# A change to a kernel

A Trainium2 kernel in raw Bass. Each change is traced through the code before it is run; then its result is given, and at the end why.

## The inputs

From the reference program:

~~~python
kernel_name = 'mk_hybrid_d1_jaxref_r8_5d40c2'
~~~

The reference program's inputs, by name, type and shape:

~~~text
L0_attn_a_x: float32 [16, 512, 128]
L0_attn_a_wq: float32 [128, 128]
L0_attn_a_wk: float32 [128, 128]
L0_attn_a_wv: float32 [128, 128]
L0_attn_a_wo: float32 [128, 128]
L0_attn_a_gn_w: float32 [128]
L0_attn_a_gn_b: float32 [128]
L0_attn_b_omega: float32 [128]
L0_attn_b_log_gamma: float32 [128]
L0_attn_b_dt: float32 []
L0_attn_b_W_psi: float32 [256, 128]
L0_attn_b_b_psi: float32 [256]
L0_attn_b_W_phi: float32 [256, 128]
L0_attn_b_b_phi: float32 [256]
L0_attn_b_W_gate: float32 [128, 128]
L0_attn_b_b_gate: float32 [128]
L0_ffn_ln1_w: float32 [128]
L0_ffn_ln1_b: float32 [128]
L0_ffn_ln2_w: float32 [128]
L0_ffn_ln2_b: float32 [128]
L0_ffn_w_qkv: float32 [128, 384]
L0_ffn_b_qkv: float32 [384]
L0_ffn_w_o: float32 [128, 128]
L0_ffn_b_o: float32 [128]
L0_ffn_w_gate: float32 [128, 8]
L0_ffn_w1: float32 [8, 128, 512]
L0_ffn_b1: float32 [8, 512]
L0_ffn_w2: float32 [8, 512, 128]
L0_ffn_b2: float32 [8, 128]
~~~

## The kernel

This version passes the check below. Parts that the changes do not touch are left out, as marked.

~~~python
from contextlib import ExitStack
import numpy as np
import concourse.bass as bass
from concourse import mybir
F32 = mybir.dt.float32
F32R = mybir.dt.float32r
I32 = mybir.dt.int32
U32 = mybir.dt.uint32
ALU = mybir.AluOpType
ACT = mybir.ActivationFunctionType
AX_X = mybir.AxisListType.X
B, T, C = 16, 512, 128
P = 128
TT = T // P
NH = 16
DH = C // NH
G = 4
NG = NH // G
# ... lines 19 to 21 left out
NE, NHID = 8, 512
HC = NHID // P
# ... lines 24 to 35 left out
def shape_constants():
    lo, hi = np.log(np.float32(1.0 - 0.999)), np.log(np.float32(1.0 - 0.9))
    gammas = (1.0 - np.exp(np.linspace(float(lo), float(hi), NH).astype(np.float32))).astype(np.float32)
# ... lines 39 to 55 left out
    return {
# ... lines 57 to 63 left out
        "c_experts": np.tile(np.arange(NE, dtype=np.float32), (P, TT)),
# ... lines 65 to 68 left out
        self.sem, self.per = sem, per
    def at(self, run, k):
        return run * self.per + k
def build(nc, a, out):
    with ExitStack() as ctx:
# ... lines 74 to 82 left out
        experts = sb("experts", [P, TT, NE])
# ... lines 84 to 93 left out
        w_gate = sb("w_gate", [P, NE])
        w1_hi = sb("w1_hi", [P, NE, NHID], F32R)
        w1_lo = sb("w1_lo", [P, NE, NHID], F32R)
        b1 = sb("b1", [P, NE * HC])
        w2 = sb("w2", [P, NE * HC, P])
        b2 = sb("b2", [NE, P])
# ... lines 100 to 112 left out
        with nc.sbuf_tensor("qk_hi", [P, 2, T], F32R) as qk_hi, nc.sbuf_tensor("qk_lo", [P, 2, T], F32R) as qk_lo:
# ... lines 114 to 116 left out
        val = sb("val", [P, TT * NH * (DH + 1) + HR])
        val_heads = val[:, 0:TT * NH * (DH + 1)].rearrange("p (t h r) -> p t h r", t=TT, h=NH)
        Qs = sb("Qs", [P, NG, T], F32R)
        Km = sb("Km", [P, NH, T], F32R)
# ... lines 121 to 123 left out
        qk_f = head_out[:, 0:2, :]
# ... lines 125 to 127 left out
        stat = sb("stat", [P, 8, 6])
        mv = sb("mv", [P, 8, 2])
        small = sb("small", [P, 8, 8])
        gn = sb("gn", [P, 6, NG])
        zn = probs[:, 0, 0, :].rearrange("p (t c) -> p t c", t=TT)
        hid = sb("hid", [P, 2, HC, T])
        tn = hid[:, 1, 2, :].rearrange("p (t c) -> p t c", t=TT)
        tT = hid[:, 1, 3, :]
# ... lines 136 to 138 left out
        t_hi = sb("t_hi", [P, T], F32R)
        t_lo = sb("t_lo", [P, T], F32R)
        logits = sb("logits", [P, TT, NE])
# ... lines 142 to 145 left out
        hot = sb("hot", [P, 2, TT, NE])
        we = sb("we", [P, TT, NE])
        weT = sb("weT", [NE, T])
# ... lines 149 to 155 left out
        sig = qk_f[:, 0, :]
        phi = probs[:, 0, 0:2, :].rearrange("p a t -> p (a t)").rearrange("p (t e) -> p t e", t=TT)
        Hn = probs[:, 1, 0:2, :].rearrange("p a (t c) -> p a t c", t=TT)
        bank = [ctx.enter_context(nc.psum_tensor(f"bank{i}", [P, T], F32)) for i in range(8)]
# ... lines 160 to 164 left out
        O_BANK, H_BANK = 5, 6
# ... lines 166 to 173 left out
        def signal(name, per):
            s = sem(name)
            sems.append(s)
            signals[name] = Signal(s, per)
            return signals[name]
        x_in = [sem("x_in"), sem("x1_in")]
        sems.extend(x_in)
        stored_it = sem("stored_it")
        sems.append(stored_it)
        vec_step = sem("vec_step")
        sems.append(vec_step)
        normed = signal("normed", 1)
        normT = signal("normT", 1)
# ... lines 187 to 193 stand in the diff
        k_kept = signal("k_kept", NG)
        k_kept_v = signal("k_kept_v", 0)
        r_scores = signal("r_scores", 3 * NH)
        r_diag = signal("r_diag", NH)
        r_rest = signal("r_rest", 2 * NH)
        r_summed = signal("r_summed", NG)
        r_kept = signal("r_kept", NG)
        gn_local = signal("gn_local", 2)
        gn_mean = signal("gn_mean", 2)
        gn_done = signal("gn_done", NG)
        r_out = signal("r_out", 1)
        a_scores = signal("a_scores", NH * TT)
        a_max = signal("a_max", NH * TT)
        a_qm = signal("a_qm", NG)
        a_qm_kept = signal("a_qm_kept", NG)
        a_scoresT = signal("a_scoresT", NH * TT)
        a_exp = signal("a_exp", NH * TT)
        a_pv = signal("a_pv", NG * TT)
        a_kept = signal("a_kept", NG)
        a_outT = signal("a_outT", NG)
        a_ctx = signal("a_ctx", NG)
# ... lines 215 to 226 stand in the diff
        m_gap_exp = signal("m_gap_exp", 1)
        m_we = signal("m_we", 1)
        m_weT = signal("m_weT", 1)
        m_weT_kept = signal("m_weT_kept", 1)
        m_bias = signal("m_bias", 1)
        m_hid = signal("m_hid", NE * HC)
        m_gelu = signal("m_gelu", NE * HC)
        m_out = signal("m_out", NE)
        m_acc = signal("m_acc", NE + 1)
        s_normed = signal("s_normed", 1)
        s_normT = signal("s_normT", 1)
        s_aT = signal("s_aT", 1)
        s_proj = signal("s_proj", 3)
# ... lines 240 to 244 left out
        with nc.Block() as block:
            loads = []
            @block.sync
            def _(sp):
                def load(dst, src):
                    loads.append(1)
                    sp.dma_start(dst, src).then_inc(loaded, 16)
                load(ident[:], a["c_identity"])
                load(hid[:, 0, :, :].rearrange("p c t -> p (c t)"), a["c_spread"])
                load(probs[:, :, :, :].rearrange("p a g t -> p (a g) t")[:, 0:NE, :],
                     a["L0_ffn_w1"].rearrange("e d h -> d e h"))
                load(qk_decay[:, 0, :], a["c_q_decay"])
                load(qk_decay[:, 1, :], a["c_k_decay"])
                load(causal[:], a["c_causal"])
                load(average[:], a["c_average"])
                load(ones_row[:], a["c_ones_row"])
                load(experts[:].rearrange("p t e -> p (t e)"), a["c_experts"])
                load(h[:, 0].rearrange("p t c -> p (t c)"), a["c_time"])
                for i, n in enumerate(("wq", "wk", "wv")):
                    load(w_ret[:, i, :], a["L0_attn_a_" + n])
                load(w_qkv[:].rearrange("p a n -> p (a n)"), a["L0_ffn_w_qkv"])
                for i in range(2):
                    load(b_qk[:, i:i + 1], a["L0_ffn_b_qkv"][C * i:C * (i + 1)].rearrange("(p o) -> p o", o=1))
                load(b_v[:], a["L0_ffn_b_qkv"][2 * C:3 * C].partition_broadcast(P))
                load(b_o[:], a["L0_ffn_b_o"].partition_broadcast(P))
                load(b_phi[:], a["L0_attn_b_b_phi"].partition_broadcast(P))
                load(w_o[:], a["L0_ffn_w_o"])
                for i, n in enumerate(("ln1_w", "ln1_b", "ln2_w", "ln2_b")):
                    load(ln_wb[:, i:i + 1], a["L0_ffn_" + n].rearrange("(p o) -> p o", o=1))
                load(w_gate[:], a["L0_ffn_w_gate"])
                load(b1[:], a["L0_ffn_b1"])
                load(w2[:], a["L0_ffn_w2"].rearrange("e (c p) n -> p (e c) n", p=P))
                load(b2[:], a["L0_ffn_b2"])
                load(w_psi[:], a["L0_attn_b_W_psi"])
                load(w_sgate[:], a["L0_attn_b_W_gate"])
                load(w_phi[:], a["L0_attn_b_W_phi"])
                load(b_psi[:], a["L0_attn_b_b_psi"])
                load(small[:, 0, 0:1], a["L0_attn_b_b_gate"].rearrange("(p o) -> p o", o=1))
                load(small[:, 1, 0:1], a["L0_attn_b_omega"].rearrange("(p o) -> p o", o=1))
                load(small[:, 2, 0:1], a["L0_attn_b_log_gamma"].rearrange("(p o) -> p o", o=1))
                load(small[:, 3, 0:1], a["L0_attn_b_dt"].partition_broadcast(P))
                sp.wait_ge(setup_step, 1)
                for g in range(G):
                    rows = slice(HR * g, HR * g + DH)
                    load(wo_ret[rows, :, :],
                         a["L0_attn_a_wo"].rearrange("(t g d) n -> g d t n", g=G, d=DH)[g])
                    load(gn_w[rows, :], a["L0_attn_a_gn_w"][g])
                    load(gn_b[rows, :], a["L0_attn_a_gn_b"][g])
                sp.wait_ge(loaded, 16 * len(loads))
            n_loads = len(loads)
            @block.vector
            def _(dve):
                done = [0]
                def link(ins):
                    done[0] += 1
                    ins.then_inc(setup_step, 1)
                    dve.wait_ge(setup_step, done[0])
# ... lines 302 to 312 left out
                w1_f = probs[:, :, :, :].rearrange("p a g t -> p (a g) t")[:, 0:NE, :]
                link(dve.tensor_copy(w1_hi[:], w1_f))
                link(dve.tensor_tensor(w1_lo[:], w1_f, w1_hi[:].bitcast(F32), ALU.subtract))
                dve.tensor_scalar(nb_sgate[:], small[:, 0, 0:1], -1.0, None, ALU.mult)
                link(dve.tensor_scalar(small[:, 4, 0:1], small[:, 3, 0:1], -1.0, None, ALU.mult))
                link(dve.tensor_tensor(small[:, 4, 0:1], small[:, 4, 0:1], small[:, 3, 0:1], ALU.max))
                ang, turns, red = h[:, 0].rearrange("p t c -> p (t c)"), aT[:], tT
                link(dve.tensor_scalar(ang, ang, small[:, 1, 0:1], small[:, 4, 0:1], ALU.mult, ALU.mult))
# ... lines 321 to 329 left out
                y, e, f = small[:, 6, 0:1], small[:, 6, 1:2], small[:, 6, 2:3]
                link(dve.tensor_tensor(y, small[:, 5, 0:1], small[:, 4, 0:1], ALU.mult))
# ... lines 332 to 337 left out
                for _ in range(8):
# ... lines 339 to 341 left out
                link(dve.tensor_scalar(rate[:], rate[:], e, None, ALU.add))
            @block.scalar
            def _(act):
                act.wait_ge(loaded, 16 * n_loads)
                act.activation(small[:, 5, 0:1], small[:, 2, 0:1], ACT.Exp).then_inc(setup_act, 1)
                act.wait_ge(setup_step, 14)
                act.activation(sin_t[:], tT, ACT.Sin).then_inc(setup_act, 1)
                act.activation(cos_t[:], tT, ACT.Sin, scale=0.5).then_inc(setup_act, 1)
        FRONT_OF_RET = (0, 2)
        FRONT_OF_ATT = (1, 3, 4, 5)
        def keys_before(m):
            return sum(NG if k in FRONT_OF_RET else 1 for k in range(m))
        def keys_shared(m, t):
# ... lines 355 to 370 stand in the diff
            cells = CELLS[other] + CELLS["att"]
            assert sum(counts) == CELLS["moe"]
            return counts + [0] * (cells - len(counts))
        def interleave(lane1, lane2, window, first):
            for count in beside(window):
                next(lane1)
                if moe_of(window, first):
                    for _ in range(count):
                        next(lane2)
        def both_lanes(stage, moe, first):
            for window in range(len(WINDOWS)):
                lane1 = (cell for kind, n in WINDOWS[window] for cell in stage(kind, n))
                m = moe_of(window, first)
                interleave(lane1, moe(*m) if m else iter(()), window, first)
        def newton_rsqrt(dve, link, v, tmp1, y):
            link(dve.tensor_scalar(y.bitcast(I32), v.bitcast(I32), 1, None, ALU.logical_shift_right))
            link(dve.tensor_scalar(y.bitcast(I32), y.bitcast(I32), -1.0, RSQRT_MAGIC, ALU.mult, ALU.add))
            for _ in range(3):
                link(dve.tensor_tensor(tmp1, y, y, ALU.mult))
                link(dve.scalar_tensor_tensor(tmp1, tmp1, 0.5, v, ALU.mult, ALU.mult))
                link(dve.scalar_tensor_tensor(y, tmp1, -1.5, y, ALU.add, ALU.mult))
        def layer_norm(dve, link, dst, src, st, means, tiny, dst2=None):
            for t in range(TT):
                last = dve.bn_stats(st[:, t, :], src[:, t, :])
            link(last)
            for t in range(TT):
                last = dve.bn_aggr(means[:, t, :], st[:, t, :])
            link(last)
            n = 2 * TT if dst2 is not None else TT
            v, tmp1, y = tiny[:, 0, 0:n], tiny[:, 1, 0:n], tiny[:, 2, 0:n]
            last = dve.tensor_scalar(v[:, 0:TT], means[:, 0:TT, 1], EPS, None, ALU.add)
            if dst2 is not None:
# ... lines 403 to 413 stand in the diff
                    last = pe.transpose(dst[:, t * P:(t + 1) * P], src[:, t, :], ident[:])
                return last
            def heads_kept(m, n_groups):
                pe.wait_ge(q_kept.sem, q_kept.at(m, n_groups))
                pe.wait_ge(k_kept.sem, k_kept.at(m, n_groups))
                pe.wait_ge(k_kept_v.sem, keys_before(m) + (n_groups if m in FRONT_OF_RET else 1))
            def spread_heads(m, t):
                behind = t - (2 if m in FRONT_OF_RET else 1)
                if behind >= 0:
                    heads_kept(m, behind + 1)
                for side in range(2):
                    dst = bank[spread_bank(m, t, side)]
                    pe.matmul(dst[:], spread[:, 2 * side, t, :], qk_hi[:, side, :], start=True, stop=False)
                    pe.matmul(dst[:], spread[:, 2 * side + 1, t, :], qk_lo[:, side, :],
                              start=False, stop=True).then_inc(spread_ready.sem, 1)
            def front(m, w):
                yield
                pe.wait_ge(normed.sem, normed.at(m, 1))
# ... lines 432 to 437 stand in the diff
                    last = pe.matmul(bank[3][:, t * P:(t + 1) * P], aT[:, t * P:(t + 1) * P],
# ... lines 439 to 445 stand in the diff
                at = (kt * NH + head) * (DH + 1)
                return val[:, at:at + HR]
            def retention(n):
                m = FRONT_OF_RET[n]
                yield from front(m, w_ret)
                for t in range(1, NG):
                    spread_heads(m, t)
                    yield
                pe.wait_ge(v_ready.sem, v_ready.at(m, 1))
                heads_kept(m, NG)
                def scores_bank(u):
                    back = u - R_BANKS
                    if back >= 0:
# ... lines 459 to 463 left out
                def head_scores(head):
                    def product(dst, kt, queries):
                        return pe.matmul(dst, Km[:, head, P * kt:P * (kt + 1)], Qs[:, head // G, queries],
                                         start=True, stop=True)
                    dst = scores_bank(3 * head)
                    for kt in range(TT):
                        last = product(dst[:, P * kt:P * (kt + 1)], kt, slice(P * kt, P * (kt + 1)))
                    last.then_inc(r_scores.sem, 1)
                    dst = scores_bank(3 * head + 1)
                    product(dst[:, 0:T - P], 0, slice(P, T)).then_inc(r_scores.sem, 1)
                    dst = scores_bank(3 * head + 2)
                    product(dst[:, 0:2 * P], 1, slice(2 * P, T))
                    product(dst[:, 2 * P:3 * P], 2, slice(3 * P, T)).then_inc(r_scores.sem, 1)
# ... lines 477 to 494 left out
                for head in range(NH):
# ... lines 496 to 503 left out
                pe.matmul(bank[0][:, 0:2 * NG], average[:], mv[:, 0:NG, :].rearrange("p t s -> p (t s)"),
# ... lines 505 to 517 left out
            def attention(n):
                m = FRONT_OF_ATT[n]
# ... lines 520 to 526 left out
                def queries_with_max(t):
# ... lines 528 to 530 left out
                    pe.matmul(bank[QM_BANK][:], spread[:, 0, t, :], qk_hi[:, 0, :], start=True, stop=False)
                    pe.matmul(bank[QM_BANK][:], spread[:, 1, t, :], qk_lo[:, 0, :], start=False, stop=False)
# ... lines 533 to 564 left out
                if moe_of(n, first):
                    pe.wait_ge(m_acc.sem, m_acc.at(moe_of(n, first)[0], NE + 1))
# ... lines 567 to 571 left out
                for step in range(NG * TT):
# ... lines 573 to 575 left out
                    for g in range(G):
# ... lines 577 to 581 left out
                        if step + LEAD < NH:
# ... lines 583 to 592 left out
                yield
                pe.wait_ge(a_ctx.sem, a_ctx.at(n, NG))
                transposes(bank[0], ctxt).then_inc(a_ctxT.sem, 1)
                yield
                pe.wait_ge(a_ctxT_kept.sem, a_ctxT_kept.at(n, 1))
                for tt in range(TT):
                    last = pe.matmul(bank[1][:, P * tt:P * (tt + 1)], ctxT[:, P * tt:P * (tt + 1)],
                                     w_o[:], start=True, stop=True)
                last.then_inc(a_proj.sem, 1)
                yield
            def scan(n):
                yield
                pe.wait_ge(s_normed.sem, s_normed.at(n, 1))
# ... lines 606 to 611 stand in the diff
                              start=True, stop=True).then_inc(s_proj.sem, 1)
                yield
                pe.wait_ge(s_u.sem, s_u.at(n, 2))
                for tt in range(TT):
                    last = pe.matmul(bank[1 + tt // 2][:, 2 * P * (tt % 2):2 * P * (tt % 2 + 1)],
                                     aT[:, P * tt:P * (tt + 1)], w_phi[:], start=True, stop=True)
                last.then_inc(s_phi.sem, 1)
                yield
                yield
                yield
                for i in range(2):
                    pe.wait_ge(s_h.sem, s_h.at(n, i + 1))
                    for tt in range(TT):
                        last = pe.transpose(bank[3 + i][:, P * tt:P * (tt + 1)],
                                            U[i][:, P * tt:P * (tt + 1)], ident[:])
                    last.then_inc(s_hT.sem, 1)
                yield
# ... lines 629 to 634 stand in the diff
                yield
                pe.wait_ge(m_tT.sem, m_tT.at(r, 1))
                for tt in range(TT):
                    last = pe.matmul(bank[O_BANK][:, NE * tt:NE * (tt + 1)], tT[:, P * tt:P * (tt + 1)],
# ... lines 639 to 644 stand in the diff
                    last = pe.transpose(bank[O_BANK][0:NE, P * tt:P * (tt + 1)], we[:, tt, :], ident[:])
                last.then_inc(m_weT.sem, 1)
                yield
                pe.wait_ge(m_weT_kept.sem, m_weT_kept.at(r, 1))
                for tt in range(TT):
# ... lines 650 to 656 stand in the diff
                        pe.wait_ge(m_gelu.sem, m_gelu.at(r, HC * (e + 1)))
                        pe.wait_ge(m_acc.sem, m_acc.at(r, e + 1))
                    for tt in range(TT // 2 * half, TT // 2 * (half + 1)):
                        for c in range(HC):
                            last = pe.matmul(bank[O_BANK][:, P * tt:P * (tt + 1)],
                                             hid[:, e % 2, c, P * tt:P * (tt + 1)],
# ... lines 663 to 684 stand in the diff
            if only_moe:
                for _ in experts_stage(*only_moe):
                    pass
            else:
                both_lanes(lambda kind, n: {"ret": retention, "att": attention, "scan": scan}[kind](n),
                           experts_stage, first)
        def scalar_program(act, first, only_moe=None):
            def keep_heads(m, t):
                act.wait_ge(spread_ready.sem, spread_ready.at(m, 2 * t + 1))
                act.copy(Qs[:, t, :], bank[spread_bank(m, t, 0)][:]).then_inc(q_kept.sem, 1)
                act.wait_ge(spread_ready.sem, spread_ready.at(m, 2 * t + 2))
                for g in range(0, G // 2 if keys_shared(m, t) else G):
                    rows = slice(HR * g, HR * (g + 1))
# ... lines 698 to 700 left out
            def front(m, n):
                yield
                act.wait_ge(normT.sem, normT.at(m, 1))
                if m in FRONT_OF_RET:
# ... lines 705 to 709 left out
                if m not in FRONT_OF_RET:
                    for i in range(2):
                        act.wait_ge(qkv_ready.sem, qkv_ready.at(m, i + 1))
                        act.activation(qk_f[:, i, :], bank[1 + i][:], ACT.Identity,
# ... lines 714 to 717 left out
            def retention(n):
                m = FRONT_OF_RET[n]
# ... lines 720 to 726 left out
                for head in range(NH):
# ... lines 728 to 743 left out
            def attention(n):
                m = FRONT_OF_ATT[n]
# ... lines 746 to 778 left out
            def scan(n):
                yield
                act.wait_ge(s_normT.sem, s_normT.at(n, 1))
                act.copy(aT[:], bank[0][:]).then_inc(s_aT.sem, 1)
                yield
                act.wait_ge(s_proj.sem, s_proj.at(n, 1))
                act.activation(sig, bank[3][:], ACT.Exp, bias=nb_sgate[:], scale=-1.0).then_inc(s_gexp.sem, 1)
                yield
                for _ in range(6):
                    yield
            def experts_stage(r, s, layer):
                yield
                act.wait_ge(m_normT.sem, m_normT.at(r, 1))
                act.activation(tT, bank[O_BANK][:], ACT.Identity,
                               bias=ln_wb[:, 3:4], scale=ln_wb[:, 2:3]).then_inc(m_tT.sem, 1)
                yield
# ... lines 795 to 803 stand in the diff
                        act.wait_ge(m_hid.sem, m_hid.at(r, i + 1))
                        if c == 0 and e >= 2:
                            act.wait_ge(m_out.sem, m_out.at(r, e - 1))
# ... lines 807 to 815 stand in the diff
                for _ in experts_stage(*only_moe):
                    pass
            else:
                both_lanes(lambda kind, n: {"ret": retention, "att": attention, "scan": scan}[kind](n),
                           experts_stage, first)
        def vector_program(dve, first, only_moe=None):
            steps = [0]
            def link(ins):
                steps[0] += 1
                ins.then_inc(vec_step, 1)
                dve.wait_ge(vec_step, steps[0])
            def keep_keys(m, t):
                dve.wait_ge(spread_ready.sem, spread_ready.at(m, 2 * t + 2))
                for g in range(G // 2, G):
                    rows = slice(HR * g, HR * (g + 1))
                    last = dve.tensor_scalar(Km[rows, G * t + g, :], bank[spread_bank(m, t, 1)][rows, :],
                                             ones_row[rows, :], None, ALU.add)
                last.then_inc(k_kept_v.sem, 1)
            def norm_ahead(window):
                kind, s = WINDOWS[window][0]
                if kind == "ret":
                    dve.wait_ge(x_in[s], 16)
                else:
                    dve.wait_ge(m_acc.sem, m_acc.at(moe_of(1 + s, first)[0], NE + 1))
                done = normed if kind == "ret" else s_normed
# ... lines 841 to 847 stand in the diff
                yield
                for i in range(2):
                    if m in FRONT_OF_RET:
                        dve.wait_ge(qkv_ready.sem, qkv_ready.at(m, i + 1))
# ... lines 852 to 860 stand in the diff
                    dve.tensor_copy(val_heads[:, :, :, 0:DH], src).then_inc(v_ready.sem, 1)
                else:
                    for t in range(TT):
                        last = dve.tensor_tensor(val_heads[:, t, :, 0:DH], src[:, t],
                                                 b_v[:].rearrange("p (h d) -> p h d", h=NH), ALU.add)
                    last.then_inc(v_ready.sem, 1)
                yield
                keep_keys(m, 0)
                yield
            def retention(n):
                m = FRONT_OF_RET[n]
                yield from front(m, n)
                for t in range(1, NG):
                    keep_keys(m, t)
                    yield
                for head in range(NH):
                    t, g = head // G, head % G
                    if g == 0 and t >= 2:
                        dve.wait_ge(r_kept.sem, r_kept.at(n, t - 1))
                        dve.bn_stats(stat[:, t - 2, :], head_out[:, t - 2, :])
# ... lines 881 to 886 left out
                for t in (NG - 2, NG - 1):
                    dve.wait_ge(r_kept.sem, r_kept.at(n, t + 1))
                    last = dve.bn_stats(stat[:, t, :], head_out[:, t, :])
                link(last)
                yield
                for t in range(NG):
                    last = dve.bn_aggr(mv[:, t, :], stat[:, t, :])
# ... lines 894 to 897 left out
                link(dve.tensor_tensor(gn[:, 2, :], mv[:, 0:NG, 0], gn[:, 0, :], ALU.subtract))
# ... lines 899 to 901 left out
                v = small[:, 0, 0:NG]
                link(dve.scalar_tensor_tensor(v, gn[:, 1, :], EPS, bank[1][:, 0:NG], ALU.add, ALU.add))
                newton_rsqrt(dve, link, v, small[:, 1, 0:NG], gn[:, 3, :])
                link(dve.tensor_tensor(gn[:, 4, :], gn[:, 3, :], gn_w[:], ALU.mult))
                link(dve.tensor_tensor(small[:, 0, 0:NG], gn[:, 0, :], gn[:, 4, :], ALU.mult))
                link(dve.tensor_tensor(gn[:, 5, :], gn_b[:], small[:, 0, 0:NG], ALU.subtract))
# ... lines 908 to 915 left out
            def attention(n):
                m, s = FRONT_OF_ATT[n], n % 2
# ... lines 918 to 928 left out
                def normalise(t):
# ... lines 930 to 936 left out
                    dst = ctxt[:, :, C // NG * t:C // NG * (t + 1)].rearrange("p q (g d) -> p q g d", g=G)
                    dve.tensor_tensor(dst, src[:, :, :, 0:DH], rden[:].unsqueeze(3).broadcast_to([P, TT, G, DH]),
# ... lines 939 to 942 left out
                for step in range(NG * TT):
                    t, kt = step // TT, step % TT
                    if step + LEAD < NH:
# ... lines 946 to 948 left out
                    if step + LEAD == NH and n + 1 < len(WINDOWS):
# ... lines 950 to 956 left out
                dve.tensor_tensor(hf, bank[1][:], hf, ALU.add).then_inc(a_h.sem, 1)
                yield
            def scan(n):
# ... lines 960 to 976 left out
                link(dve.tensor_tensor(rot[1], W[0], W[1], ALU.subtract))
# ... lines 978 to 985 left out
                dve.tensor_tensor(U[0], tmp[0], tmp[1], ALU.subtract).then_inc(s_h.sem, 1)
# ... lines 987 to 995 left out
                for i in range(2):
                    for t in range(TT):
                        last = dve.bn_stats(stat[:, TT * i + t, :], bank[3 + i][:, P * t:P * (t + 1)])
                link(last)
                for j in range(2 * TT):
                    last = dve.bn_aggr(mv[:, j, :], stat[:, j, :])
                link(last)
                v, t1, y = small[:, 0, :], small[:, 1, :], small[:, 2, :]
                link(dve.tensor_scalar(v, mv[:, :, 1], TINY, None, ALU.add))
                newton_rsqrt(dve, link, v, t1, y)
                link(dve.tensor_tensor(y, y, mv[:, :, 1], ALU.mult))
# ... lines 1007 to 1009 left out
                for i in range(2):
                    for t in range(TT):
                        j = TT * i + t
                        last = dve.tensor_scalar(Hn[:, i, t, :], bank[3 + i][:, P * t:P * (t + 1)],
                                                 mv[:, j, 0:1], y[:, j:j + 1], ALU.subtract, ALU.mult)
                link(last)
                for i in range(2):
                    last = dve.tensor_tensor(Hn[:, i], Hn[:, i], phi[:, :, P * i:P * (i + 1)], ALU.mult)
                link(last)
                link(dve.tensor_tensor(Hn[:, 0], Hn[:, 0], Hn[:, 1], ALU.add))
                link(dve.tensor_tensor(xs, xs, Hn[:, 0], ALU.add))
                yield
            def experts_stage(r, s, layer):
                if not (layer == 1 and s == 1):
                    dve.wait_ge(a_h.sem, a_h.at(s + 2 * layer, 1))
                layer_norm(dve, link, tn, h[:, s], m_stat, m_mv, m_small).then_inc(m_normed.sem, 1)
# ... lines 1026 to 1033 stand in the diff
                    last = dve.max(top[:, t, :], logits[:, t, :])
                link(last)
                for t in range(TT):
                    last = dve.max_index(top_i[:, t, :], top[:, t, :], logits[:, t, :])
                dve.tensor_tensor(gw[:, 0, :], top[:, :, 1], top[:, :, 0], ALU.subtract).then_inc(m_gap.sem, 1)
                yield
                dve.wait_ge(m_gap.sem, m_gap.at(r, 1))
                link(dve.tensor_copy(top_f[:], top_i[:]))
                for k in range(2):
                    last = dve.tensor_tensor(hot[:, k], experts[:],
                                             top_f[:, :, k:k + 1].broadcast_to([P, TT, NE]), ALU.is_equal)
                dve.wait_ge(m_gap_exp.sem, m_gap_exp.at(r, 1))
                link(last)
# ... lines 1047 to 1049 left out
                for k in range(2):
                    last = dve.tensor_tensor(hot[:, k], hot[:, k],
                                             gw[:, 2 + k, :].unsqueeze(2).broadcast_to([P, TT, NE]), ALU.mult)
# ... lines 1053 to 1055 left out
                dve.wait_ge(m_weT.sem, m_weT.at(r, 1))
                dve.tensor_copy(weT[:], bank[O_BANK][0:NE, :]).then_inc(m_weT_kept.sem, 1)
                yield
                dve.wait_ge(m_bias.sem, m_bias.at(r, 1))
                if not (layer == 1 and s == 1):
                    dve.wait_ge(a_xh.sem, a_xh.at(s + 2 * layer, 1))
                xf = x[:, s].rearrange("p t c -> p (t c)")
                dve.tensor_tensor(xf, bank[O_BANK][:], xf, ALU.add).then_inc(m_acc.sem, 1)
                yield
                def weigh(e):
                    dve.wait_ge(m_out.sem, m_out.at(r, e + 1))
                    dve.wait_ge(m_acc.sem, m_acc.at(r, e + 1))
                    for t in range(TT):
# ... lines 1069 to 1080 stand in the diff
            if only_moe:
                for _ in experts_stage(*only_moe):
                    pass
# ... lines 1084 to 1095 stand in the diff
            def tokens(dram, b):
                return dram[b].rearrange("(t p) c -> p t c", p=P)
            sp.dma_start(x[:, 0], tokens(a["x"], 2 * pair)).then_inc(x_in[0], 16)
            if not first:
                sp.wait_ge(m_acc.sem, m_acc.at(0, NE + 1))
                sp.dma_start(tokens(out, 2 * pair - 1), x[:, 1]).then_inc(stored_it, 16)
                sp.wait_ge(stored_it, 16)
            sp.dma_start(x[:, 1], tokens(a["x"], 2 * pair + 1)).then_inc(x_in[1], 16)
            sp.wait_ge(m_acc.sem, m_acc.at(3 - int(first), NE + 1))
            sp.dma_start(tokens(out, 2 * pair), x[:, 0]).then_inc(stored_it, 16)
            sp.wait_ge(stored_it, 16 if first else 32)
        def restart():
            nums = sorted(s.num for s in sems)
            assert nums == list(range(nums[0], nums[-1] + 1))
            nc.all_engine_barrier(sems_to_clear=range(nums[0], nums[-1] + 1))
        def one_pair(pair, first):
            with nc.Block() as block:
                @block.sync
                def _(sp):
# ... lines 1115 to 1121 stand in the diff
                @block.scalar
                def _(act):
                    scalar_program(act, first)
                @block.vector
                def _(dve):
                    vector_program(dve, first)
            restart()
        one_pair(0, True)
        with nc.Fori(1, B // 2) as pair:
# ... lines 1131 to 1136 stand in the diff
            @block.scalar
            def _(act):
                scalar_program(act, False, last_moe)
            @block.vector
            def _(dve):
                vector_program(dve, False, last_moe)
            @block.sync
            def _(sp):
                sp.wait_ge(m_acc.sem, m_acc.at(0, NE + 1))
                sp.dma_start(out[B - 1].rearrange("(t p) c -> p t c", p=P), x[:, 1]).then_inc(stored_it, 16)
                sp.wait_ge(stored_it, 16)
_TRANSPOSED = ("L0_attn_a_wq", "L0_attn_a_wk", "L0_attn_a_wv", "L0_attn_a_wo",
               "L0_attn_b_W_psi", "L0_attn_b_W_phi", "L0_attn_b_W_gate")
def kernel(**inputs):
# ... lines 1151 to 1173 left out
    return r.results[0]["out"]
~~~

## The check

Each version is built for the chip and then run in the instruction-level simulator with its race detector on. The run must end, and the outputs must be finite and agree with the reference within bounds. A version can fail by a data race, a semaphore race, a deadlock, NaN or inf, wrong values, a read of memory that it has not written, or a refusal by the build. The simulator fills memory that was never written with NaN and refuses most reads of bytes that still belong to an earlier tile.

## Change 1, to the kernel above

~~~diff
--- before.py
+++ after.py
@@ -187,7 +187,9 @@
         aT_ready = signal("aT_ready", 1)
         qkv_ready = signal("qkv_ready", 3)
         qk_biased = signal("qk_biased", 2)
-        qk_split = signal("qk_split", 2)
+        q_hi = signal("q_hi", 1)
+        q_split = signal("q_split", 1)
+        k_split = signal("k_split", 1)
         v_ready = signal("v_ready", 1)
         spread_ready = signal("spread_ready", 8)
         q_kept = signal("q_kept", NG)
@@ -215,12 +217,14 @@
         a_ctxT = signal("a_ctxT", 1)
         a_ctxT_kept = signal("a_ctxT_kept", 1)
         a_proj = signal("a_proj", 1)
+        a_z = signal("a_z", 1)
         a_zb = signal("a_zb", 1)
         a_h = signal("a_h", 1)
         a_xh = signal("a_xh", 1)
         m_normed = signal("m_normed", 1)
         m_normT = signal("m_normT", 1)
         m_tT = signal("m_tT", 1)
+        m_hi = signal("m_hi", 1)
         m_split = signal("m_split", 1)
         m_logits = signal("m_logits", 1)
         m_gap = signal("m_gap", 1)
@@ -355,16 +359,16 @@
             return m in FRONT_OF_RET or t == 0
         def spread_bank(m, t, side):
             return ((X_BANK, 2), (0, 1))[t % 2 if m in FRONT_OF_RET else 0][side]
-        CELLS = {"ret": 7 + NH + 5, "att": 4 + G + 1 + NG * TT + 3, "scan": 9, "moe": 6 + NE + 2 * NE}
+        CELLS = {"ret": 7 + NH + 5, "att": 4 + G + 1 + NG * TT + 3, "scan": 9, "moe": 6 + 3 * (NE - 1) + 2}
         WINDOWS = ((("ret", 0), ("att", 0)), (("ret", 1), ("att", 1)),
                    (("scan", 0), ("att", 2)), (("scan", 1), ("att", 3)))
         def moe_of(window, first):
             if first and window == 0:
                 return None
             return window - int(first), (1, 0, 1, 0)[window], (1, 0, 0, 1)[window]
-        RET_BESIDE = [1] * 6 + [0] + [1, 1, 1, 1, 1, 1, 1, 1, 1, 1, 1, 1, 1, 0, 0, 0] + [1, 1, 1, 1, 1]
-        SCAN_BESIDE = [1, 1, 1, 2, 2, 3, 2, 2, 2]
-        ATT_BESIDE = {"ret": [2, 1, 1, 1, 1, 0, 0, 0], "scan": [3, 2, 2, 2, 1, 2, 1, 1]}
+        RET_BESIDE = [1, 0, 1, 1, 1, 1, 1] + [1, 1, 1, 0] * 4 + [2, 2, 1, 0, 0]
+        SCAN_BESIDE = [1, 0, 1, 1, 2, 3, 2, 2, 2]
+        ATT_BESIDE = {"ret": [3, 1, 1, 1], "scan": [3, 2, 2, 2, 2, 2, 1, 1]}
         def beside(window):
             other = WINDOWS[window][0][0]
             counts = (RET_BESIDE if other == "ret" else SCAN_BESIDE) + ATT_BESIDE[other]
@@ -403,11 +407,13 @@
                 last = dve.tensor_scalar(v[:, TT:n], means[:, 0:TT, 1], 1.0 + EPS, EPS * EPS, ALU.mult, ALU.add)
             link(last)
             newton_rsqrt(dve, link, v, tmp1, y)
-            for k, to in enumerate((dst, dst2) if dst2 is not None else (dst,)):
+            results = []
+            for k, to in ((1, dst2), (0, dst)) if dst2 is not None else ((0, dst),):
                 for t in range(TT):
                     last = dve.tensor_scalar(to[:, t, :], src[:, t, :], means[:, t, 0:1],
                                              y[:, TT * k + t:TT * k + t + 1], ALU.subtract, ALU.mult)
-            return last
+                results.append(last)
+            return results if dst2 is not None else last
         def tensor_program(pe, first, only_moe=None):
             def transposes(dst, src):
                 for t in range(TT):
@@ -432,6 +438,8 @@
                 transposes(bank[0], z_next if m in FRONT_OF_RET else zn).then_inc(normT.sem, 1)
                 yield
                 pe.wait_ge(aT_ready.sem, aT_ready.at(m, 1))
+                if m == FRONT_OF_RET[1]:
+                    pe.wait_ge(a_h.sem, a_h.at(0, 1))
                 for i in range(2):
                     pe.matmul(bank[1 + i][:], w[:, i, :], aT[:], start=True, stop=True).then_inc(qkv_ready.sem, 1)
                 for t in range(TT):
@@ -439,7 +447,8 @@
                                      w[:, 2, :], start=True, stop=True)
                 last.then_inc(qkv_ready.sem, 1)
                 yield
-                pe.wait_ge(qk_split.sem, qk_split.at(m, 2))
+                pe.wait_ge(q_split.sem, q_split.at(m, 1))
+                pe.wait_ge(k_split.sem, k_split.at(m, 1))
                 spread_heads(m, 0)
                 yield
             def values(kt, head):
@@ -606,6 +615,7 @@
                 transposes(bank[0], z_next).then_inc(s_normT.sem, 1)
                 yield
                 pe.wait_ge(s_aT.sem, s_aT.at(n, 1))
+                pe.wait_ge(a_h.sem, a_h.at(1 + n, 1))
                 pe.matmul(bank[3][:], w_sgate[:], aT[:], start=True, stop=True).then_inc(s_proj.sem, 1)
                 for i in range(2):
                     pe.matmul(bank[1 + i][:], w_psi[:, P * i:P * (i + 1)], aT[:],
@@ -629,6 +639,17 @@
                 yield
                 yield
             def experts_stage(r, s, layer):
+                def hidden(e):
+                    for c in range(HC):
+                        i = e * HC + c
+                        if i >= 2:
+                            pe.wait_ge(m_gelu.sem, m_gelu.at(r, i - 1))
+                        cols = slice(P * c, P * (c + 1))
+                        dst = bank[H_BANK + i % 2]
+                        pe.matmul(dst[:], w1_hi[:, e, cols], t_hi[:], start=True, stop=False)
+                        pe.matmul(dst[:], w1_hi[:, e, cols], t_lo[:], start=False, stop=False)
+                        pe.matmul(dst[:], w1_lo[:, e, cols], t_hi[:], start=False,
+                                  stop=True).then_inc(m_hid.sem, 1)
                 yield
                 pe.wait_ge(m_normed.sem, m_normed.at(r, 1))
                 transposes(bank[O_BANK], tn).then_inc(m_normT.sem, 1)
@@ -639,6 +660,8 @@
                                      w_gate[:], start=True, stop=True)
                 last.then_inc(m_logits.sem, 1)
                 yield
+                pe.wait_ge(m_split.sem, m_split.at(r, 1))
+                hidden(0)
                 yield
                 pe.wait_ge(m_we.sem, m_we.at(r, 1))
                 for tt in range(TT):
@@ -650,7 +673,6 @@
                     last = pe.matmul(bank[O_BANK][:, P * tt:P * (tt + 1)], weT[:, P * tt:P * (tt + 1)],
                                      b2[:], start=True, stop=True)
                 last.then_inc(m_bias.sem, 1)
-                pe.wait_ge(m_split.sem, m_split.at(r, 1))
                 yield
                 def output(e, half):
                     if half == 0:
@@ -663,22 +685,12 @@
                                              w2[:, e * HC + c, :], start=(c == 0), stop=(c == HC - 1))
                     if half == 1:
                         last.then_inc(m_out.sem, 1)
-                for e in range(NE):
-                    for c in range(HC):
-                        i = e * HC + c
-                        if i >= 2:
-                            pe.wait_ge(m_gelu.sem, m_gelu.at(r, i - 1))
-                        cols = slice(P * c, P * (c + 1))
-                        dst = bank[H_BANK + i % 2]
-                        pe.matmul(dst[:], w1_hi[:, e, cols], t_hi[:], start=True, stop=False)
-                        pe.matmul(dst[:], w1_hi[:, e, cols], t_lo[:], start=False, stop=False)
-                        pe.matmul(dst[:], w1_lo[:, e, cols], t_hi[:], start=False,
-                                  stop=True).then_inc(m_hid.sem, 1)
-                    yield
-                    if e:
-                        for half in range(2):
-                            output(e - 1, half)
-                            yield
+                for e in range(1, NE):
+                    hidden(e)
+                    yield
+                    for half in range(2):
+                        output(e - 1, half)
+                        yield
                 for half in range(2):
                     output(NE - 1, half)
                     yield
@@ -795,9 +807,6 @@
                 yield
                 act.wait_ge(m_gap.sem, m_gap.at(r, 1))
                 act.activation(gw[:, 1, :], gw[:, 0, :], ACT.Exp).then_inc(m_gap_exp.sem, 1)
-                yield
-                yield
-                yield
                 for e in range(NE):
                     for c in range(HC):
                         i = e * HC + c
@@ -807,9 +816,8 @@
                         act.activation(hid[:, e % 2, c, :], bank[H_BANK + i % 2][:],
                                        ACT.Gelu_apprx_tanh, bias=b1[:, i:i + 1]).then_inc(m_gelu.sem, 1)
                     yield
-                    if e:
-                        yield
-                        yield
+                    yield
+                    yield
                 yield
                 yield
             if only_moe:
@@ -841,7 +849,9 @@
                 layer_norm(dve, link, z_next, x[:, s], stat, mv, small).then_inc(done.sem, 1)
             def front(m, s):
                 if m not in FRONT_OF_RET:
-                    layer_norm(dve, link, z, x[:, s], stat, mv, small, zn).then_inc(normed.sem, 1)
+                    twice, once = layer_norm(dve, link, z, x[:, s], stat, mv, small, zn)
+                    twice.then_inc(normed.sem, 1)
+                    once.then_inc(a_z.sem, 1)
                 elif s == 0:
                     norm_ahead(0)
                 yield
@@ -852,9 +862,13 @@
                         link(dve.tensor_tensor(qk_f[:, i, :], bank[1 + i][:], qk_decay[:, i, :], ALU.mult))
                     else:
                         dve.wait_ge(qk_biased.sem, qk_biased.at(FRONT_OF_ATT.index(m), i + 1))
-                    link(dve.tensor_copy(qk_hi[:, i, :], qk_f[:, i, :]))
-                    dve.tensor_tensor(qk_lo[:, i, :], qk_f[:, i, :], qk_hi[:, i, :].bitcast(F32),
-                                      ALU.subtract).then_inc(qk_split.sem, 1)
+                    high = dve.tensor_copy(qk_hi[:, i, :], qk_f[:, i, :])
+                    if i == 0:
+                        high.then_inc(q_hi.sem, 1)
+                    else:
+                        link(high)
+                        dve.tensor_tensor(qk_lo[:, 1, :], qk_f[:, 1, :], qk_hi[:, 1, :].bitcast(F32),
+                                          ALU.subtract).then_inc(k_split.sem, 1)
                 dve.wait_ge(qkv_ready.sem, qkv_ready.at(m, 3))
                 src = bank[3][:].rearrange("p (t h d) -> p t h d", t=TT, h=NH)
                 if m in FRONT_OF_RET:
@@ -1026,8 +1040,7 @@
                 yield
                 yield
                 dve.wait_ge(m_tT.sem, m_tT.at(r, 1))
-                link(dve.tensor_copy(t_hi[:], tT))
-                dve.tensor_tensor(t_lo[:], tT, t_hi[:].bitcast(F32), ALU.subtract).then_inc(m_split.sem, 1)
+                dve.tensor_copy(t_hi[:], tT).then_inc(m_hi.sem, 1)
                 dve.wait_ge(m_logits.sem, m_logits.at(r, 1))
                 link(dve.tensor_copy(logits[:].rearrange("p t e -> p (t e)"), bank[O_BANK][:, 0:TT * NE]))
                 for t in range(TT):
@@ -1069,12 +1082,11 @@
                         last = dve.scalar_tensor_tensor(x[:, s, t, :], bank[O_BANK][:, P * t:P * (t + 1)],
                                                         we[:, t, e:e + 1], x[:, s, t, :], ALU.mult, ALU.add)
                     last.then_inc(m_acc.sem, 1)
-                for e in range(NE):
-                    yield
-                    if e:
-                        yield
-                        weigh(e - 1)
-                        yield
+                for e in range(1, NE):
+                    yield
+                    yield
+                    weigh(e - 1)
+                    yield
                 yield
                 weigh(NE - 1)
                 yield
@@ -1084,12 +1096,27 @@
             else:
                 both_lanes(lambda kind, n: {"ret": retention, "att": attention, "scan": scan}[kind](n),
                            experts_stage, first)
-        def pool_program(pool):
+        def pool_program(pool, first, only_moe=None):
+            def split_tokens(r):
+                pool.wait_ge(m_hi.sem, m_hi.at(r, 1))
+                pool.tensor_tensor(t_lo[:], tT, t_hi[:].bitcast(F32), ALU.subtract).then_inc(m_split.sem, 1)
+            if only_moe:
+                split_tokens(only_moe[0])
+                return
+            def split_queries(m):
+                pool.wait_ge(q_hi.sem, q_hi.at(m, 1))
+                pool.tensor_tensor(qk_lo[:, 0, :], qk_f[:, 0, :], qk_hi[:, 0, :].bitcast(F32),
+                                   ALU.subtract).then_inc(q_split.sem, 1)
             for n in range(4):
                 s = n % 2
-                pool.wait_ge(normed.sem, normed.at(FRONT_OF_ATT[n], 1))
+                if WINDOWS[n][0][0] == "ret":
+                    split_queries(FRONT_OF_RET[n])
+                if moe_of(n, first):
+                    split_tokens(moe_of(n, first)[0])
+                pool.wait_ge(a_z.sem, a_z.at(n, 1))
                 pool.tensor_tensor(h[:, s], z[:], b_o[:].unsqueeze(1).broadcast_to([P, TT, C]),
                                    ALU.add).then_inc(a_zb.sem, 1)
+                split_queries(FRONT_OF_ATT[n])
                 pool.wait_ge(a_h.sem, a_h.at(n, 1))
                 pool.tensor_tensor(x[:, s], x[:, s], h[:, s], ALU.add).then_inc(a_xh.sem, 1)
         def sync_program(sp, pair, first):
@@ -1115,7 +1142,7 @@
                     sync_program(sp, pair, first)
                 @block.gpsimd
                 def _(pool):
-                    pool_program(pool)
+                    pool_program(pool, first)
                 @block.tensor
                 def _(pe):
                     tensor_program(pe, first)
@@ -1131,6 +1158,9 @@
             one_pair(pair, False)
         last_moe = (0, 1, 1)
         with nc.Block() as block:
+            @block.gpsimd
+            def _(pool):
+                pool_program(pool, False, last_moe)
             @block.tensor
             def _(pe):
                 tensor_program(pe, False, last_moe)
~~~

### Trace

1. Hunks, in order.
- Signals: `qk_split` becomes `q_hi`, `q_split`, `k_split`; `a_z` and `m_hi` are added. Net four more semaphores.
- Schedule: `CELLS["moe"]`, `RET_BESIDE`, `SCAN_BESIDE`, `ATT_BESIDE`.
- `layer_norm`: `dst2` is written before `dst`, and two last instructions are returned.
- PE `front` and `scan`: new `a_h` waits; `front` waits for `q_split` and `k_split`.
- PE experts: `hidden(e)`, banks 6 and 7, with `hidden(0)` moved to before the gating transposes.
- ACT and DVE experts: the yields are regrouped; the `t_lo` subtract leaves DVE.
- DVE `front`: `normed` now comes from zn and `a_z` from z; `qk_lo[:, 0]` leaves DVE.
- Pool: `split_tokens` and `split_queries`, and a Pool program in the last block.

2. Do the counts still sum? NG = 4, TT = 4, NE = 8. `moe` is 6 + 21 + 2 = 29. `RET_BESIDE` has 7 + 16 + 5 = 28 entries, matching `ret` = 28, and sums to 6 + 12 + 5 = 23; `ATT_BESIDE["ret"]` adds 6, giving 29. `SCAN_BESIDE` has 9 entries summing to 14; its att list sums to 15, again 29. The assert holds.

3. Does each engine yield 29 times, aligned?
- PE: six yields (start, transposes, logits, `hidden(0)`, weT, bias), 7 × 3 in the loop, and 2 at the end: 29.
- ACT: three yields up to the `m_gap` wait, 8 × 3, and 2: 29. Gelu of e=0 is in segment 4, as is PE's `hidden(0)`; e=1 is in segment 7 on both; e=7 is in segment 25 on both.
- DVE: the old total of 30 with 24 from the loop and tail implies six before it, one of them in lines left out. New: 6 + 21 + 2 = 29. `weigh(0)` is in segment 9 with `output(0, 1)`; `weigh(7)` is in segment 29 with `output(7, 1)`.
The lanes remain aligned.

4. Can `hidden(0)` deadlock? It waits for `m_split`, incremented by Pool after `m_hi`, which DVE raises in segment 3 after `m_tT`, from ACT segment 2. At i=2 it needs `m_gelu.at(r, 1)`. ACT reaches that gelu after the Exp, which needs `m_gap`, from DVE segment 3, which needs `m_logits`, from PE segment 3. All of these precede `hidden(0)` in program order. No cycle.

5. Can Pool's fixed order block? In a ret window it serves ret queries, tokens, `a_z`, att queries, `a_h`. DVE raises `q_hi` in ret cell 2. With counts 1,0,1,1,1 the third moe segment, which raises `m_hi`, is at cell 3; att norms come later. In a scan window the tokens are at cell 3 and `a_z` only after nine cells. In first window 0 `moe_of` gives None and tokens are skipped. Pool waits for nothing ahead of its turn. The preceding window's Pool item needs `a_h(n-1)`, which does not depend on window n, so that closes too.

6. Values of the waits. m runs 0 (ret 0), 1, 2 (ret 1), 3, 4, 5; Pool calls `split_queries` in exactly that order, so `q_split` reaches m+1 for `q_split.at(m, 1)`. `q_hi`, `k_split` and `m_hi` have DVE as their only incrementer, once per use. `m_hi.at(r)` uses r = window − first, 0..2 or 0..3; the last block uses r = 0 after `restart()`. `a_z.at(n, 1)` gives 1..4. Each new semaphore goes through `signal`, so it is in the range cleared. No wait can be met by a foreign increment.

7. Is qk_lo[:, 0] safe? Pool reads `qk_f[:, 0, :]` and `qk_hi[:, 0, :]` after `q_hi`. In ret, qk_f is a linked DVE write before the copy; in att, DVE waited for `qk_biased` first, so ACT's write is ordered through DVE. PE reads both halves after `q_split` and `k_split`. For overwriting: the next `q_hi` comes after `qkv_ready(m)` from PE matmuls issued behind the earlier spreads, and the Trainium skill's page on TensorE states that matmuls start and complete in program order. The next front's writer of qk_hi or qk_f likewise follows `qkv_ready`, behind PE's `q_split` wait, so Pool's reads are over. In ret, head_out (which qk_f aliases) is refilled only after scores that follow that wait. The space of qk_hi and qk_lo is released by its `with`; what overlays it is in lines left out, but Pool's write follows a DVE write to the sibling buffer, so earlier DVE work and PE work are ordered before it.

8. t_lo and tT: tT is `hid[:, 1, 3, :]`, and gelu for e=1 overwrites it. Could Pool still be reading? That gelu needs `m_hid` ≥ 5 or more, and PE issued `hidden(0)` after the `m_split` wait. Closed. `t_lo` from the previous round is read by `hidden(7)`, which precedes `m_out` of that round, which DVE awaited in `weigh`, well before the new `m_hi`.

9. Banks 6 and 7 are touched earlier in the window. Could the previous attention still hold them? `m_normed` follows DVE's `a_h` wait for att s+2·layer, which is the preceding window (windows 1, 2, 3 give att 0, 1, 2). Window 0 follows the barrier. In the same window, ret spreads use banks 0 to 2 and `X_BANK`. Its number is left out, but the before-version already ran hidden work beside attention's X_BANK spread, with independent evacuation by ACT, and two such users of one bank would have had no ordering. Lines printed show no use of 6 or 7 in front.

10. Bank 1: ATT's final projection is read by DVE's `hf` add, which raises `a_h`. Moving the moe transposes from cell 1 to cell 2 takes PE's `m_normed` wait behind the qkv matmuls. That would uncover bank 1, but `pe.wait_ge(a_h.sem, a_h.at(0, 1))` stands before them for ret 1, and `a_h.at(1 + n, 1)` before scan n's projections. Bank 0 is transposed into earlier, but PE had already waited for `a_ctxT_kept`, so its reader is done. The gap is covered.

11. `layer_norm`: k=1 uses y[:, 4..7], k=0 uses y[:, 0..3]; the indices follow k, so the values are unchanged. `results[0]` is zn's last and drives `normed`, whose printed att reader is the transposes of zn. z and the last read of x[:, s] are guarded by `a_z`, and Pool waits for that before writing h and later x. The single-output path still returns `last`.

12. Legality: Pool's operands t_hi, tT, t_lo, qk_f, qk_hi and qk_lo are all SBUF, so the PSUM ban does not apply. fp32 subtract to an F32R output is the same dtype combination DVE used. The Trainium skill's GPSIMD page warns that cores are not ordered between Pool instructions; here each output is not read by the next Pool instruction, and partitions match anyway. Whether Pool accepts the F32R output is not stated there; a small doubt remains.

13. Weighing: counts, waits and overwrites close. The riskiest new access is the Pool read of tT against the e=1 gelu, closed by `pe.wait_ge(m_split.sem, m_split.at(r, 1))` before `hidden(0)`; next is bank 1, closed by the added `a_h` waits. The forecast is a pass, with remaining doubt in bank numbers and overlays left out.

Verdict before the run: it passes the check (chance of passing: 87 in 100).

### Result

The version passed the check.

## Why change 1 passed

A near version failed with a data race:

~~~text
PsumBankConflict: PSUM bank conflict (core 0): PE WRITE(bank1) and the earlier DVE READ(bank1) both use PSUM bank 1, partitions 0-31, and nothing orders them: the earlier instruction is DVE instruction #281 and engine PE is only synchronized with DVE instructions through #280.
Prior Instruction I-5273 : DVE TensorTensor wait:S[a_proj]>=1 out=[dt.float32@h_set:[[1024, 128], [1, 512]]] in=[dt.float32@bank1_set:[[512, 128], [1, 512]], dt.float32@h_set:[[1024, 128], [1, 512]]] op=AluOpType.add  update:S[a_h]++1
[cut]
~~~

From that version to this one:

~~~diff
--- before.py
+++ after.py
@@ -439,4 +439,6 @@
                 yield
                 pe.wait_ge(aT_ready.sem, aT_ready.at(m, 1))
+                if m == FRONT_OF_RET[1]:
+                    pe.wait_ge(a_h.sem, a_h.at(0, 1))
                 for i in range(2):
                     pe.matmul(bank[1 + i][:], w[:, i, :], aT[:], start=True, stop=True).then_inc(qkv_ready.sem, 1)
@@ -614,4 +616,5 @@
                 yield
                 pe.wait_ge(s_aT.sem, s_aT.at(n, 1))
+                pe.wait_ge(a_h.sem, a_h.at(1 + n, 1))
                 pe.matmul(bank[3][:], w_sgate[:], aT[:], start=True, stop=True).then_inc(s_proj.sem, 1)
                 for i in range(2):
~~~

Bank 1 is where the near version broke. Attention ends with `dve.tensor_tensor(hf, bank[1][:], hf, ALU.add).then_inc(a_h.sem, 1)`; the next window's first projections, in `front` or in `scan`, write `bank[1 + i]`.

Under the old leading counts of 1, the expert lane's `m_normed` wait stood in cell 1, before the projections of cell 2. Because DVE awaits `a_h` before that norm, this wait also covered bank 1. The new counts begin 1, 0, 1, so the second expert segment follows the projections in cell 2. The cover is gone.

The lines that restore it are `pe.wait_ge(a_h.sem, a_h.at(0, 1))` for the second retention front and `pe.wait_ge(a_h.sem, a_h.at(1 + n, 1))` in scan.

The near version lacks exactly these two. Its message names the DVE TensorTensor I-5273, which updates `a_h`, as the earlier reader of bank1, with PE synchronized only through #280 and not #281. The PE write is cut off; it is likely the second retention front's first projection.

The deciding rule is the message's: PE may not write a bank that DVE reads with nothing ordering them. The Trainium skill's PSUM page also makes such an overlap a hardware error. The chip was not run.

The trace in hindsight. The forecast was right. Step 10 decided it: it found the expert transposes moved from cell 1 to cell 2, saw that bank 1 lost its cover, and named both added waits.



The counts of steps 2 and 3 recompute: 23 + 6 and 14 + 15 are 29, and each engine's expert lane has 29 yields, one DVE yield being inferred from the old total of 30.

Step 9 closed banks 6 and 7 partly by what the earlier version did, with `X_BANK` left out. Step 7's overlay of the released space also rested on left-out lines. The pass settles both for the simulator, and settles step 12's doubt over Pool's F32R output for this build and the simulator.

To carry over. When interleave counts move one lane's wait behind another lane's matmuls, check which PSUM bank reads that wait was covering by accident, and that something still orders those reads before the new write, such as an explicit wait on the reader's semaphore.
